# A change to a kernel

A Trainium2 kernel in Tile for eight cores. Each change is traced through the code before it is run; then its result is given, and at the end why.

## The inputs

From the reference program:

~~~python
kernel_name = 'mk_adj_preln_d1_adj_r2_ccd68d'
_drawn_inputs = setup_float32
def setup_float32(seed: int=0):
    np.random.seed(seed)
    _w = jnp.asarray
    def _rec_inputs():
        import jax
        import jax.numpy as jnp
        _gk = jax.random.key(0)
        x = -9.806e-05 + 1 * jax.random.normal(jax.random.fold_in(_gk, 1), (4096, 64), jnp.float32)
        _a = jax.random.bernoulli(jax.random.fold_in(_gk, 2), 0.00390625, (4096, 4096))
        _a = jnp.logical_or(_a, jnp.swapaxes(_a, -1, -2))
        _a = jnp.logical_or(_a, jnp.eye(4096, dtype=bool))
        _af = _a.astype(jnp.float32)
        adj = _af
        return (x, adj)
    x, adj = _rec_inputs()
    def _L0_gnn_setup():
        import jax, jax.numpy as jnp
        import numpy as np
        N, D_IN, D_OUT = (4096, 64, 64)
        MAX_NEIGH = 100
        DECAY = 0.5
        key = jax.random.key(0)
        k1, k2, k3, k4 = jax.random.split(key, 4)
        stdv = 1.0 / np.sqrt(D_OUT)
        inputs = {'input': jax.random.normal(k1, (N, D_IN), dtype=jnp.float32), 'adj': jax.random.randint(k2, (N, N), 0, 2).astype(jnp.float32), 'weight': jax.random.uniform(k3, (D_IN, D_OUT), minval=-stdv, maxval=stdv, dtype=jnp.float32), 'bias': jax.random.uniform(k4, (D_OUT,), minval=-stdv, maxval=stdv, dtype=jnp.float32)}
        return inputs
    _L0_gnn_all = _L0_gnn_setup()
    _L0_gnn_in = {k: v for k, v in _L0_gnn_all.items() if k in ('weight', 'bias')}
    del _L0_gnn_all
    return {'x': x, 'adj': adj, 'L0_gnn_weight': _L0_gnn_in['weight'], 'L0_gnn_bias': _L0_gnn_in['bias']}
def setup_float32(seed=0):
    import zlib
    import numpy as np
    out = dict(_drawn_inputs(seed))
    spreads = {}
    factors = {}
    for name, (base, spread) in spreads.items():
        noise = np.random.default_rng([zlib.crc32(name.encode()), seed]).standard_normal(out[name].shape)
        drawn = base * np.exp(spread * noise) if base else spread * noise
        out[name] = jnp.asarray(drawn.astype(out[name].dtype))
    for name, factor in factors.items():
        out[name] = (out[name] * factor).astype(out[name].dtype)
    return out
def setup_inputs():
    return {k: jnp.asarray(v).astype(jnp.bfloat16) for k, v in setup_float32(0).items()}
~~~

## The kernel

This version passes the check below.

~~~python
import concourse.bass as bass
from concourse import mybir
BF = mybir.dt.bfloat16
F32 = mybir.dt.float32
I16 = mybir.dt.int16
ALU = mybir.AluOpType
ACTF = mybir.ActivationFunctionType
ENG = mybir.EngineType
def input_shard_spec():
    return {"adj": (("core_a", "core_b", "hbm"), None)}
def kernel(tc, ins, outs):
    nc = tc.nc
    x, adj, wt, bias = ins["x"], ins["adj"], ins["L0_gnn_weight"], ins["L0_gnn_bias"]
    out = outs[0]
    R = 512
    NB = 32
    groups = [(30, 2), (26, 4), (22, 4), (18, 4), (14, 4), (10, 4), (6, 4), (2, 4), (0, 2)]
    XAT = 2
    LATE = 3
    TA = 3
    gof = {lo + k: gi for gi, (lo, n) in enumerate(groups) for k in range(n)}
    with tc.sbuf_pool(name="sb", bufs=1) as sb, tc.psum_pool(name="ps", bufs=1) as ps:
        xt = sb.tile([128, 2048], BF, name="xt")
        raw = {}
        def load(gi):
            lo, n = groups[gi]
            raw[gi] = sb.tile([128, n, R], BF, name=f"raw{gi}")
            nc.sync.dma_start_transpose(out=raw[gi][:], in_=adj[:, lo * 128:(lo + n) * 128])
        with tc.manual_schedule(engines={ENG.SP}):
            for gi in range(len(groups)):
                if gi == XAT:
                    nc.sync.dma_start_transpose(
                        out=xt[:].rearrange("p (c r) -> p c r", c=1),
                        in_=x[:, :].flatten().rearrange("(r c) -> r c", c=128))
                load(gi)
        tri = sb.tile([128, 2, 64], BF, name="tri")
        nc.gpsimd.memset(tri[:], -128.0)
        for par in range(2):
            nc.gpsimd.affine_select(out=tri[:, par, :], in_=tri[:, par, :], pattern=[[-2, 64]],
                                    compare_op=ALU.is_ge, fill=0.0, base=-par, channel_multiplier=1)
            nc.gpsimd.affine_select(out=tri[:, par, :], in_=tri[:, par, :], pattern=[[-2, 64]],
                                    compare_op=ALU.not_equal, fill=12800.0, base=-par, channel_multiplier=1)
        neg = sb.tile([128, 128], BF, name="neg")
        nc.vector.memset(neg[:], -128.0)
        warm = sb.tile([128, 512], BF, name="warm")
        nc.vector.memset(warm[:], 1.0)
        eps = sb.tile([128, 1], F32, name="eps")
        nc.vector.memset(eps[:], 1e-5)
        pre = sb.tile([128, 1], F32, name="pre")
        nc.scalar.activation(pre[:], eps[:], ACTF.Sqrt)
        cen = sb.tile([128, 128], BF, name="cen")
        nc.vector.memset(cen[:], 0.0)
        for q in range(2):
            nc.vector.memset(cen[q * 64:(q + 1) * 64, q * 64:(q + 1) * 64], -1.0 / 64)
        nc.gpsimd.affine_select(out=cen[:], in_=cen[:], pattern=[[-1, 128]],
                                compare_op=ALU.not_equal, fill=63.0 / 64, base=0, channel_multiplier=1)
        wv = sb.tile([128, 65], BF, name="wv")
        nc.vector.memset(wv[:, 64:65], 1.0 / 64)
        for q in range(2):
            nc.scalar.dma_start(out=wv[q * 64:(q + 1) * 64, 0:64], in_=wt[:, :])
        bb = sb.tile([128, 64], BF, name="bb")
        nc.scalar.dma_start(out=bb[:], in_=bias[:].unsqueeze(0).to_broadcast([128, 64]))
        pid = nc.gpsimd.partition_id()
        xr = sb.tile([128, 4, 64], BF, name="xr")
        nc.gpsimd.dma_start(out=xr[:], in_=x[bass.ds(pid * R, R), :].rearrange("(p t) d -> p t d", t=4))
        xb = sb.tile([128, 4, 64], F32, name="xb")
        nc.gpsimd.tensor_tensor(out=xb[:], in0=xr[:], in1=bb[:].unsqueeze(1).to_broadcast([128, 4, 64]), op=ALU.add)
        sup = [sb.tile([128, n, 64], BF, name=f"sup{n0}") for n0, n in [(25, 7), (18, 7), (11, 7), (4, 7), (0, 4)]]
        accA = ps.tile([128, TA, 64], F32, name="accA")
        accB = ps.tile([128, 4 - TA, 64], F32, name="accB")
        hr = [sb.tile([128, 512], BF, name=f"hr{q}") for q in range(4)]
        hq = [sb.tile([128, 512], BF, name=f"hq{q}") for q in range(4)]
        cps = {}
        def center(q):
            cps[q] = ps.tile([128, 512], F32, name="c", tag="wk", bufs=6)
            nc.tensor.matmul(cps[q][:], lhsT=cen[:], rhs=xt[:, q * 512:(q + 1) * 512], start=True, stop=True)
        def rectify(q, dve):
            if dve:
                nc.vector.tensor_scalar(out=hr[q][:], in0=cps[q][:], scalar1=0.0, scalar2=None, op0=ALU.max)
            else:
                nc.scalar.activation(hr[q][:], cps[q][:], ACTF.Relu)
        def square(q):
            nc.scalar.activation(hq[q][:], cps[q][:], ACTF.Square)
        sups = [(25, 7), (18, 7), (11, 7), (4, 7), (0, 4)]
        sps, rss = {}, {}
        def sup_mm(i):
            b0, n = sups[i]
            s = sps[i] = ps.tile([128, n, 65], F32, name="s", tag="wk", bufs=6)
            for src, c0, c1 in ((hq, 64, 65), (hr, 0, 64)):
                for k in range(n):
                    q, r = divmod(b0 + k, 8)
                    for par in range(2):
                        rows = slice(par * 64, par * 64 + 64)
                        nc.tensor.matmul(s[rows, k, c0:c1], lhsT=src[q][rows, r * 64:(r + 1) * 64],
                                         rhs=wv[rows, c0:c1], start=(src is hq and k == 0),
                                         stop=(src is hr and k == n - 1), skip_group_check=True)
        def sup_std(i):
            rss[i] = sb.tile([128, sups[i][1]], F32, name=f"sd{i}")
            nc.scalar.activation(rss[i][:], sps[i][:, :, 64], ACTF.Sqrt, bias=eps[:])
        def sup_inv(i):
            sd = rss[i]
            rss[i] = sb.tile([128, sups[i][1]], F32, name=f"rs{i}")
            nc.vector.reciprocal(rss[i][:], sd[:])
        def sup_mul(i):
            b0, n = sups[i]
            nc.vector.tensor_tensor(out=sup[i][:], in0=sps[i][:, :, 0:64],
                                    in1=rss[i][:].unsqueeze(2).to_broadcast([128, n, 64]), op=ALU.mult)
        def sup_of(b):
            for i, (b0, n) in enumerate(sups):
                if b >= b0:
                    return sup[i][:, b - b0, :]
        w, wB = {}, {}
        def out_t(b, t):
            acc, k, first = (accA, t, 0) if t < TA else (accB, t - TA, TA)
            gi = gof[b]
            if gi < LATE:
                lhsT = w[b][:, t::4]
            elif t < TA:
                lhsT = w[b][:, t::TA]
            else:
                lhsT = wB[gi][:, b - groups[gi][0], t - TA::4 - TA]
            nc.tensor.matmul(acc[:, k, :], lhsT=lhsT.bitcast(BF), rhs=sup_of(b), start=(b == NB - 1 and t == first),
                             stop=(b == 0), skip_group_check=True)
        tril = tri[:].rearrange("p a l -> p (a l)")
        every = [sb.tile([128, 8, n, 64], BF, name=f"every{n}") for n in (TA, 4 - TA)]
        oview = out[:, :].rearrange("(r p t) d -> p r t d", r=8, p=128)
        with tc.manual_schedule(engines={ENG.PE, ENG.DVE, ENG.Activation, ENG.Pool}):
            wps = ps.tile([128, 512], F32, name="wps", tag="wk", bufs=6)
            def dummies(k):
                for _ in range(k):
                    nc.tensor.matmul(wps[:], lhsT=warm[:, 0:128], rhs=warm[:], start=True, stop=True)
            mq, cq, pt = {}, {}, {}
            ready, emitted = [NB], [NB - 1]
            def m(b):
                return mq[gof[b]][:, b - groups[gof[b]][0], :]
            def carry(b):
                return m(31) if b == 30 else cq[gof[b]][:, b - groups[gof[b]][0], :]
            def mask(b, n):
                gi = gof[b]
                lo, total = groups[gi]
                if gi not in mq:
                    mq[gi] = sb.tile([128, total, R], BF, name=f"mq{gi}")
                k = b - n + 1 - lo
                nc.vector.tensor_scalar(out=mq[gi][:, k:k + n, :], in0=raw[gi][:, k:k + n, :], scalar1=0.0,
                                        scalar2=None, op0=ALU.not_equal)
            def slot(b):
                gi = gof[b]
                if gi not in cq:
                    cq[gi] = sb.tile([128, groups[gi][1], R], BF, name=f"cq{gi}")
                return carry(b)
            def add(b):
                if 0 <= b < 30:
                    nc.vector.tensor_tensor(out=slot(b), in0=carry(b + 1), in1=m(b + 1), op=ALU.add)
            def prep(gi):
                lo, n = groups[gi]
                mask(lo + n - 1, n)
                if n == 4:
                    add(lo + 2)
                    add(lo + 1)
                    t = sb.tile([128, R], BF, name=f"two{gi}")
                    nc.gpsimd.tensor_tensor(out=t[:], in0=m(lo + 1), in1=m(lo), op=ALU.add)
                    nc.gpsimd.tensor_tensor(out=slot(lo), in0=carry(lo + 1), in1=m(lo + 1), op=ALU.add)
                    nc.vector.tensor_tensor(out=slot(lo - 1), in0=carry(lo + 1), in1=t[:], op=ALU.add)
                else:
                    add(lo)
            def mm(b):
                full = gof[b] < LATE
                cols = (lambda v: v) if full else (lambda v: v.rearrange("k (p t) -> k p t", t=4)[:, :, 0:TA])
                p = ps.tile([128, R if full else 128 * TA], F32, name="p", tag="wk", bufs=6)
                pt[b] = p[:]
                o = p[:] if full else p[:].rearrange("k (p t) -> k p t", t=TA)
                nc.tensor.matmul(o, lhsT=tril, rhs=cols(m(b)), start=True, stop=(b == NB - 1))
                if b < NB - 1:
                    nc.tensor.matmul(o, lhsT=neg[:], rhs=cols(carry(b)), start=False, stop=True)
            def relu(b):
                t = sb.tile([128, pt[b].shape[-1]], I16, name=f"w{b}")
                w[b] = t[:]
                nc.scalar.activation(w[b], pt[b], ACTF.Relu)
            def late(gi):
                n, q = 4 - TA, groups[gi][1]
                p = ps.tile([128, q, 128 * n], F32, name="pB", tag="wk", bufs=6)
                o = p[:].rearrange("k b (p t) -> k b p t", t=n)
                cols = lambda v: v.rearrange("k b (p t) -> k b p t", t=4)[:, :, :, TA:4]
                nc.tensor.matmul(o, lhsT=tril, rhs=cols(mq[gi][:]), start=True, stop=False)
                nc.tensor.matmul(o, lhsT=neg[:], rhs=cols(cq[gi][:]), start=False, stop=True)
                wB[gi] = sb.tile([128, q, 128 * n], I16, name=f"wB{gi}")
                nc.scalar.activation(wB[gi][:], p[:], ACTF.Relu)
            def late_outs(gi):
                lo, n = groups[gi]
                for b in range(lo + n - 1, lo - 1, -1):
                    for t in range(TA, 4):
                        out_t(b, t)
            def sup_out(i):
                sup_mul(i)
                ready[0] = sups[i][0]
            def outs(b, most=NB):
                for _ in range(most):
                    e = emitted[0]
                    if e >= max(b, ready[0]):
                        for t in range(4 if gof[e] < LATE else TA):
                            out_t(e, t)
                        emitted[0] -= 1
            def block(b, most=2):
                mm(b)
                relu(b)
                outs(b + 2, most)
            dummies(8)
            for b in (31, 30):
                mask(b, 1)
                mm(b)
                relu(b)
            add(29)
            mask(29, 2)
            add(28)
            mask(27, 2)
            for b in range(29, 25, -1):
                mm(b)
                relu(b)
                if b > 26:
                    add(b - 2)
            for q in (3, 2, 1, 0):
                center(q)
            rectify(3, True)
            rectify(2, True)
            square(3)
            square(2)
            rectify(1, False)
            square(1)
            dummies(4)
            prep(2)
            mm(25)
            relu(25)
            sup_mm(0)
            sup_std(0)
            mm(24)
            relu(24)
            sup_mm(1)
            sup_std(1)
            rectify(0, False)
            square(0)
            mm(23)
            relu(23)
            mm(22)
            sup_inv(0)
            sup_inv(1)
            sup_out(0)
            sup_out(1)
            relu(22)
            sup_mm(2)
            sup_std(2)
            outs(25)
            prep(3)
            mm(21)
            sup_mm(3)
            relu(21)
            sup_std(3)
            sup_inv(2)
            sup_inv(3)
            sup_out(2)
            block(20)
            sup_mm(4)
            sup_std(4)
            prep(4)
            block(19)
            sup_out(3)
            block(18)
            prep(5)
            sup_inv(4)
            sup_out(4)
            for gi in range(4, len(groups)):
                if gi > 5:
                    prep(gi)
                lo, n = groups[gi]
                for b in range(lo + n - 1, lo - 1, -1):
                    block(b, 2)
            with tc.collective(replica_groups=[list(range(8))], shared_outs=[e[:] for e in every], sems=2) as cc:
                def finish(acc, t0, t1):
                    k = 1 if t0 else 0
                    res = sb.tile([128, (t1 - t0) * 64], BF, name=f"res{k}")
                    nc.vector.scalar_tensor_tensor(out=res[:].rearrange("p (t d) -> p t d", d=64), in0=acc[:],
                                                   scalar=float(2 ** 27), in1=xb[:, t0:t1, :], op0=ALU.mult, op1=ALU.add)
                    cc.remote_dma_broadcast_einops(every[k][:], res[:].rearrange("p (t d) -> p t d", d=64),
                                                   remote_sem=cc.sems[k], repeat="R p t d -> S p R t d")
                    cc.wait_inc(cc.sems[k], 16, acquire=[every[k][:]])
                    nc.sync.dma_start(out=oview[:, :, t0:t1, :], in_=every[k][:])
                late(LATE)
                outs(0)
                finish(accA, 0, TA)
                for gi in range(LATE + 1, len(groups)):
                    late(gi)
                    late_outs(gi - 1)
                late_outs(len(groups) - 1)
                finish(accB, TA, 4)
~~~

## The check

Each version is built for the chip and then run in the instruction-level simulator with its race detector on. The run must end, and the outputs must be finite and agree with the reference within bounds. A version can fail by a data race, a semaphore race, a deadlock, NaN or inf, wrong values, a read of memory that it has not written, or a refusal by the build. The simulator fills memory that was never written with NaN and refuses most reads of bytes that still belong to an earlier tile. Tile gives a tile its slot at its first write; tiles of one tag take their slots in the order in which the code first writes them, while other ready work may be reordered; a deadlock over slots is found when the kernel is built.

## Change 1, to the kernel above

~~~diff
--- before.py
+++ after.py
@@ -67,16 +67,17 @@
         nc.gpsimd.tensor_tensor(out=xb[:], in0=xr[:], in1=bb[:].unsqueeze(1).to_broadcast([128, 4, 64]), op=ALU.add)
         sup = [sb.tile([128, n, 64], BF, name=f"sup{n0}") for n0, n in [(25, 7), (18, 7), (11, 7), (4, 7), (0, 4)]]
         accA = ps.tile([128, TA, 64], F32, name="accA")
-        accB = ps.tile([128, 4 - TA, 64], F32, name="accB")
+        bankB = ps.tile([128, 512], F32, name="bankB")
+        accB = bankB[:, 0:(4 - TA) * 64].rearrange("p (t d) -> p t d", d=64)
         hr = [sb.tile([128, 512], BF, name=f"hr{q}") for q in range(4)]
         hq = [sb.tile([128, 512], BF, name=f"hq{q}") for q in range(4)]
         cps = {}
         def center(q):
             cps[q] = ps.tile([128, 512], F32, name="c", tag="wk", bufs=6)
             nc.tensor.matmul(cps[q][:], lhsT=cen[:], rhs=xt[:, q * 512:(q + 1) * 512], start=True, stop=True)
-        def rectify(q, dve):
-            if dve:
-                nc.vector.tensor_scalar(out=hr[q][:], in0=cps[q][:], scalar1=0.0, scalar2=None, op0=ALU.max)
+        def rectify(q, eng):
+            if eng is not nc.scalar:
+                eng.tensor_scalar(out=hr[q][:], in0=cps[q][:], scalar1=0.0, scalar2=None, op0=ALU.max)
             else:
                 nc.scalar.activation(hr[q][:], cps[q][:], ACTF.Relu)
         def square(q):
@@ -125,10 +126,9 @@
         every = [sb.tile([128, 8, n, 64], BF, name=f"every{n}") for n in (TA, 4 - TA)]
         oview = out[:, :].rearrange("(r p t) d -> p r t d", r=8, p=128)
         with tc.manual_schedule(engines={ENG.PE, ENG.DVE, ENG.Activation, ENG.Pool}):
-            wps = ps.tile([128, 512], F32, name="wps", tag="wk", bufs=6)
             def dummies(k):
                 for _ in range(k):
-                    nc.tensor.matmul(wps[:], lhsT=warm[:, 0:128], rhs=warm[:], start=True, stop=True)
+                    nc.tensor.matmul(bankB[:], lhsT=warm[:, 0:128], rhs=warm[:], start=True, stop=True)
             mq, cq, pt = {}, {}, {}
             ready, emitted = [NB], [NB - 1]
             def m(b):
@@ -151,18 +151,28 @@
             def add(b):
                 if 0 <= b < 30:
                     nc.vector.tensor_tensor(out=slot(b), in0=carry(b + 1), in1=m(b + 1), op=ALU.add)
-            def prep(gi):
-                lo, n = groups[gi]
-                mask(lo + n - 1, n)
+            two = {}
+            def pair(gi):
+                lo, n = groups[gi]
+                two[gi] = sb.tile([128, R], BF, name=f"two{gi}")
+                nc.gpsimd.tensor_tensor(out=two[gi][:], in0=m(lo + 1), in1=m(lo), op=ALU.add)
+            def prep(gi, fill=()):
+                fill = list(fill)
+                def between():
+                    if fill:
+                        fill.pop(0)()
+                lo, n = groups[gi]
                 if n == 4:
                     add(lo + 2)
+                    between()
                     add(lo + 1)
-                    t = sb.tile([128, R], BF, name=f"two{gi}")
-                    nc.gpsimd.tensor_tensor(out=t[:], in0=m(lo + 1), in1=m(lo), op=ALU.add)
+                    between()
                     nc.gpsimd.tensor_tensor(out=slot(lo), in0=carry(lo + 1), in1=m(lo + 1), op=ALU.add)
-                    nc.vector.tensor_tensor(out=slot(lo - 1), in0=carry(lo + 1), in1=t[:], op=ALU.add)
+                    nc.vector.tensor_tensor(out=slot(lo - 1), in0=carry(lo + 1), in1=two[gi][:], op=ALU.add)
                 else:
                     add(lo)
+                while fill:
+                    between()
             def mm(b):
                 full = gof[b] < LATE
                 cols = (lambda v: v) if full else (lambda v: v.rearrange("k (p t) -> k p t", t=4)[:, :, 0:TA])
@@ -220,56 +230,72 @@
                     add(b - 2)
             for q in (3, 2, 1, 0):
                 center(q)
-            rectify(3, True)
-            rectify(2, True)
+            rectify(3, nc.vector)
+            rectify(2, nc.vector)
             square(3)
             square(2)
-            rectify(1, False)
-            square(1)
-            dummies(4)
-            prep(2)
+            rectify(1, nc.gpsimd)
+            rectify(0, nc.gpsimd)
+            dummies(3)
+            mask(25, 4)
             mm(25)
             relu(25)
+            add(24)
+            mm(24)
+            add(23)
+            square(1)
+            square(0)
             sup_mm(0)
+            sup_mm(1)
             sup_std(0)
-            mm(24)
+            sup_std(1)
+            add(22)
             relu(24)
-            sup_mm(1)
-            sup_std(1)
-            rectify(0, False)
-            square(0)
             mm(23)
             relu(23)
-            mm(22)
             sup_inv(0)
             sup_inv(1)
+            add(21)
+            mm(22)
             sup_out(0)
+            relu(22)
             sup_out(1)
-            relu(22)
+            outs(25)
             sup_mm(2)
+            sup_mm(3)
+            sup_mm(4)
             sup_std(2)
-            outs(25)
-            prep(3)
+            sup_std(3)
+            sup_std(4)
+            mask(21, 4)
+            pair(3)
+            sup_inv(2)
             mm(21)
-            sup_mm(3)
             relu(21)
-            sup_std(3)
-            sup_inv(2)
-            sup_inv(3)
+            prep(3, [lambda: sup_inv(3), lambda: sup_inv(4), lambda: mask(17, 4)])
+            pair(4)
+            mm(20)
+            relu(20)
+            outs(22, 3)
             sup_out(2)
-            block(20)
-            sup_mm(4)
-            sup_std(4)
-            prep(4)
-            block(19)
             sup_out(3)
-            block(18)
-            prep(5)
-            sup_inv(4)
+            def halves(gi):
+                if gi == len(groups):
+                    return []
+                lo, n = groups[gi]
+                if n == 2:
+                    return [lambda: mask(lo + 1, 2)]
+                def second():
+                    mask(lo + 1, 2)
+                    pair(gi)
+                return [lambda: mask(lo + 3, 2), second]
+            prep(4, halves(5))
+            block(19, 3)
             sup_out(4)
+            block(18, 2)
             for gi in range(4, len(groups)):
-                if gi > 5:
-                    prep(gi)
+                if gi > 4:
+                    prep(gi, halves(gi + 1))
                 lo, n = groups[gi]
                 for b in range(lo + n - 1, lo - 1, -1):
                     block(b, 2)
@@ -277,7 +303,7 @@
                 def finish(acc, t0, t1):
                     k = 1 if t0 else 0
                     res = sb.tile([128, (t1 - t0) * 64], BF, name=f"res{k}")
-                    nc.vector.scalar_tensor_tensor(out=res[:].rearrange("p (t d) -> p t d", d=64), in0=acc[:],
+                    nc.vector.scalar_tensor_tensor(out=res[:].rearrange("p (t d) -> p t d", d=64), in0=acc,
                                                    scalar=float(2 ** 27), in1=xb[:, t0:t1, :], op0=ALU.mult, op1=ALU.add)
                     cc.remote_dma_broadcast_einops(every[k][:], res[:].rearrange("p (t d) -> p t d", d=64),
                                                    remote_sem=cc.sems[k], repeat="R p t d -> S p R t d")
@@ -285,7 +311,7 @@
                     nc.sync.dma_start(out=oview[:, :, t0:t1, :], in_=every[k][:])
                 late(LATE)
                 outs(0)
-                finish(accA, 0, TA)
+                finish(accA[:], 0, TA)
                 for gi in range(LATE + 1, len(groups)):
                     late(gi)
                     late_outs(gi - 1)
~~~

### Trace

1. The diff in order.
 - `accB` becomes a view of a new `bankB` tile, [128, 512] F32, one whole PSUM bank.
 - `rectify(q, eng)` takes an engine instead of a flag.
 - `wps` (tag `wk`) is removed, and `dummies` writes `bankB[:]`.
 - `prep` loses its `mask` call and its inline `two` add. `pair(gi)` and the `fill` hooks appear.
 - The head schedule is reordered, with `rectify(1, nc.gpsimd)` and `rectify(0, nc.gpsimd)`. The three late `sup_mm` calls are now adjacent.
 - `halves(gi)` hands the next group's masks to `prep`.
 - `finish` takes `acc` as a view.

2. PSUM space. `accA` is 3 × 64 × 4 = 768 bytes, padded to one bank. `bankB` is 512 × 4 = 2048 bytes, one bank. The `wk` tag has 6 slots; its largest tiles are 2048 bytes (`c`, full `p`), `s` is 7 × 65 × 4 = 1820, and `pB` with q = 4 is 4 × 128 × 4 = 2048. That makes 1 + 1 + 6 = 8 banks, which is all there are and fits.

3. Do the warm-up matmuls spoil the accumulator in `bankB`? `dummies(8)` and `dummies(3)` write all 512 columns with `start=True`. The first `accB` matmul is `out_t(31, 3)`, where `first` = TA = 3, so `start` is true. It is reached through `outs(25)`, later on PE than both `dummies` calls. The Trainium skill's PSUM page says a `first_mm` matmul clears the written-bits of its bank and quadrants and overwrites, so the dummy product does not survive in columns 0 to 63. No dummy follows. This closes.

4. The view itself. `bankB[:, 0:64].rearrange("p (t d) -> p t d", d=64)` is [128, 1, 64]. `out_t` uses `acc[:, k, :]` with k = 0, and `finish(accB, TA, 4)` reads `acc` as a view, matching `res` of 64 columns. `finish(accA[:], 0, TA)` supplies a view as well. Both shapes agree.

5. `rectify` on each engine. The new body is:
 `if eng is not nc.scalar:` then `eng.tensor_scalar(out=hr[q][:], in0=cps[q][:], scalar1=0.0, ..., op0=ALU.max)`.
 For q = 3 and q = 2, `eng` is `nc.vector`. `cps[q]` is a PSUM tile (`cps[q] = ps.tile([128, 512], F32, name="c", tag="wk", bufs=6)`), and `hr[q]` is SBUF bf16. VectorE may read one tensor input from PSUM, so these two are legal.

6. For q = 1 and q = 0, `eng` is `nc.gpsimd`. Is there a branch that sends it elsewhere? `nc.gpsimd is not nc.scalar` is true, so the call is `nc.gpsimd.tensor_scalar` with `in0=cps[1][:]`, then `cps[0][:]`. Is that operand still in PSUM? `center(q)` is the only writer of `cps[q]`; it allocates from `ps`, opened by `tc.psum_pool`, and no copy to SBUF lies between. The engine is named outright rather than left to `nc.any`, so nothing reroutes the instruction. The skill's PSUM page states that GpSimd has no PSUM port, and that an op on it with a PSUM operand fails the back end's verifier ("GPSIMD Instructions cannot access PSUM"). The passing code used its flag `False` here, giving `nc.scalar.activation`, and its remaining `nc.gpsimd` compute reads only SBUF: `tri`, `cen`, `xr`, `bb`, masks and carries. So this operand is new and illegal, on every schedule.

7. Remaining places: the carries. `add(24)` reads `carry(25)`, slot 3 of `cq[2]`, written by `add(25)` in the loop at b = 27, and `m(25)`, written by `mask(25, 4)`. Then `add(23)`, `add(22)` and `add(21)` follow in order; `add(21)` creates `cq[3]` and fills slot 3. Every `mm` follows its `add`: `mm(24)` after `add(24)`, `mm(23)` after `add(23)`, `mm(22)` after `add(22)`, `mm(21)` after `add(21)`. This replaces the old `prep(2)` completely.

8. The masks and `two`. `mask(21, 4)` and `pair(3)` precede `prep(3)`. Inside `prep(3)` the third hook, `mask(17, 4)`, runs in the closing loop, before `pair(4)`. `prep(4, halves(5))` runs `mask(13, 2)`... checking the index: group 5 is (10, 4), so the hooks are `mask(13, 2)` covering 12 and 13, then `second` with `mask(11, 2)` covering 10 and 11, then `pair(5)`. All precede `prep(5)`. For group 8, (0, 2), `halves(8)` is `mask(1, 2)`, run in `prep(7)`; `prep(8)` does only `add(0)`, with `carry(1)` written by `prep(7)` as `slot(lo - 1)`, lo = 2. `halves(9)` returns an empty list. No tile is read before its writer.

9. Slots of `wk`. First writes run p31, p30, p29 to p26, c3 to c0, p25, p24, s0, s1, p23, p22, s2, s3, s4, p21, p20, p19. Before s2, `sup_out(0)` and `sup_out(1)` are issued on DVE, which ends s0 and s1. At p19, s2 and s3 have their `sup_out` queued ahead; s4 waits until after `block(19)`. Even with s2, s3, s4, p21, p20 and p19 all live the count is 6. The `sup_std` reads of column 64 follow their matmuls, and squares 1 and 0 precede `sup_mm(1)` and `sup_mm(4)`. No cycle shows.

10. Output order. `outs(22, 3)` emits only while `e >= max(b, ready[0])`, and `ready[0]` is 18 after `sup_out(1)`, so `sup[0]` and `sup[1]` are written by then. The final `outs(0)` drains the rest, with no limit below NB.

11. Weighing. The bank sharing, the split masks, the carries and the slot order all close on printed lines. One fault stands and needs no particular schedule: `rectify(1, nc.gpsimd)` and `rectify(0, nc.gpsimd)` hand a PSUM operand to GpSimd. It is met while the kernel is built, ahead of any run. The forecast is a refusal by the build.

Verdict before the run: the build refuses it (chance of passing: 3 in 100).

### Result

The version was refused by the build.

~~~text
ValueError: I-241 (InstTensorScalarPtr): ins[0], tensor 'c_233', is in PSUM, which the Pool engine (nc.gpsimd) cannot read or write, and the compiler refuses it. Issue this instruction on nc.vector or nc.scalar, or give it a tensor in SBUF
~~~

## Trying a fix

Step 6 found this fault: `ins[0]` of the refused instruction, 'c_233', is a `c` tile that `center` puts in PSUM, and the two `nc.gpsimd` calls of `rectify` pass one each. Both must move; `nc.vector` keeps them off ScalarE, as the change intended.

~~~diff
--- before.py
+++ after.py
@@ -235,6 +235,6 @@
             square(3)
             square(2)
-            rectify(1, nc.gpsimd)
-            rectify(0, nc.gpsimd)
+            rectify(1, nc.vector)
+            rectify(0, nc.vector)
             dummies(3)
             mask(25, 4)
~~~

All four calls now read one PSUM operand on VectorE, which is legal. They precede `mask(25, 4)` on that queue and need only `center`, so the slots of c1 and c0 can still come free after `square(1)` and `square(0)`. No tile or bank is added. The remaining risk is a fault in the reordered masks, carries or `bankB` that the refusal hid; the recount of those found none. Chance of passing: 91 in 100.

The patched version passed the check.

The run confirms that the refusal is gone and that the reordered head, split masks and shared `bankB` pass together; it tests none of them alone, and the patched version was not run on a chip. The patch cures the fault. It gives up the move of two rectifications to Pool: they now stand on VectorE ahead of `mask(25, 4)`. The message also allows `nc.scalar` or a tensor in SBUF.

## Why change 1 failed

GpSimd has no access to PSUM, so a Pool instruction may not name a PSUM tile as an operand; the Trainium skill's page on PSUM gives the rule, and the build enforces it. Before the change, `rectify(1, False)` and `rectify(0, False)` took the `nc.scalar.activation` branch, and ScalarE may read PSUM. The change passes `nc.gpsimd` in both calls, so `eng.tensor_scalar` becomes a Pool instruction whose `in0=cps[q][:]` is in PSUM.

On a chip. The build refuses this version, so no program exists and nothing reaches a chip.

The trace in hindsight. The forecast was right. Step 6 decided it: `nc.gpsimd is not nc.scalar` is true, `cps[q]` is still in PSUM, and the engine is named outright. A recount agrees with 1 + 1 + 6 banks in step 2, six `wk` tiles in step 9, `ready[0]` of 18 in step 10, and `mask(13, 2)` and `mask(11, 2)` in step 8.

The refusal itself settles none of the doubts closed in steps 3, 7, 8 and 9, because it reports one operand and came before any run. The patched version keeps the shared `bankB`, the split masks and the order in which the `wk` tiles are written, and it passed, so together those hold in the simulator.

To carry over. When a change passes an engine in as a parameter or moves an instruction to `nc.gpsimd`, check where every operand lives at each call site, because a PSUM tile such as a matmul result is refused on that engine.
